# A change to a kernel

A Trainium2 kernel in raw Bass. Each change is traced through the code before it is run; then its result is given, and at the end why.

## The inputs

From the reference program:

~~~python
kernel_name = 'mk_decoder_preln_d1_seqx_r4_f5f559'
~~~

The reference program's inputs, by name, type and shape:

~~~text
x: float32 [4, 512, 512]
ctx_2048: float32 [4, 512, 512]
L0_attn_Wq: float32 [512, 2048]
L0_attn_bq: float32 [2048]
L0_attn_Wk: float32 [512, 2048]
L0_attn_bk: float32 [2048]
L0_attn_Wv: float32 [512, 2048]
L0_attn_bv: float32 [2048]
L0_attn_Wo: float32 [2048, 512]
L0_attn_bo: float32 [512]
L0_xattn_gamma: float32 []
L0_ffn_w1: float32 [1365, 512]
L0_ffn_w3: float32 [1365, 512]
L0_ffn_w2: float32 [512, 1365]
~~~

## The kernel

This version passes the check below. Parts that the changes do not touch are left out, as marked.

~~~python
from collections import namedtuple
from contextlib import ExitStack
import concourse.bass as bass
from concourse import mybir
F32 = mybir.dt.float32
F32R = mybir.dt.float32r
I32 = mybir.dt.int32
ACT = mybir.ActivationFunctionType
ALU = mybir.AluOpType
AX = mybir.AxisListType.X
P = 128
B, T, C = 4, 512, 512
CK = C // P
TJ = T // P
NH, HG = 16, 4
GROUPS = NH // HG
PB = 2
PASSES = B // PB
EPS = 1e-5
SCALE_A = float(P) ** -0.5
XH, XD = 8, 64
SCALE_X = float(XD) ** -0.5
HID = int(2 * C * 4 / 3)
HC = -(-HID // P)
HP = HC * P
KAPPA = 64.0
WP = 105
WS = HID * C // WP // GROUPS
# ... lines 29 to 35 stand in the diff
def ternary_steps(j):
    return [k // 2 for k in range(max(0, SLOTS * j - CK + 1), SLOTS * j + 3 * CK) if k % 2 == 0 and k // 2 < TERNARY]
# ... lines 38 to 64 left out
A = {key: n for n, key in enumerate(attention_tiles())}
# ... lines 66 to 76 left out
def split(u):
    return u + 1 - sum(v <= u for v in T_PAIR)
Mem = namedtuple("Mem", "x1d kd vd qst kh kl vts pe_x pxh pxl x2 s t r ring")
PLACES = (0, 1, 2, 3, 4, 5, 8, 6, 7)
FIRST_STEP = (-2, 6, 15, 24)
def early_step(g, place):
    order = PLACES if g in (1, 2) else range(2 * CK)
    if place not in order:
# ... lines 85 to 97 stand in the diff
    pe.matmul(out, wh, xl, start=False, stop=False, skip_group_check=shared)
    return pe.matmul(out, wl, xh, start=False, stop=stop, skip_group_check=shared)
def decoder_block(nc, x, ctx, wk, wq, wo, wvt, bk, bq, bv_col, bo, gamma, w1t, w3t, w2t, out):
    x1_dram = nc.dram_tensor("x1_scratch", [B, T, C], F32, kind="Internal").ap()
    stat_dram = nc.dram_tensor("stat_scratch", [B, T, 2], F32, kind="Internal").ap()
# ... lines 103 to 106 left out
    stack = ExitStack()
    with stack:
        def sem(name):
            return stack.enter_context(nc.semaphore(name))
        s = {}
        for name in (
# ... lines 113 to 122 left out
            "xmx", "xrinv", "xpn", "pxh", "x3n", "x3h", "link_b",
            "tanh", "gate_sp", "gate_dve", "gate_pool", "y", "y_out",
        ):
            s[name] = sem("s_" + name)
        ident = stack.enter_context(nc.sbuf_tensor("ident", [P, P], F32))
        wsum = stack.enter_context(nc.sbuf_tensor("wsum", [P, 3, GROUPS], F32))
# ... lines 129 to 137 stand in the diff
        mx, nmx = (stack.enter_context(nc.sbuf_tensor(n, [P, 2, 4], F32)) for n in ("mx", "nmx"))
        rs, rinv = (stack.enter_context(nc.sbuf_tensor(n, [P, GROUPS, 2, 4], F32)) for n in ("rs", "rinv"))
        bank = [stack.enter_context(nc.psum_tensor(f"bank{i}", [P, 512], F32)) for i in range(8)]
# ... lines 141 to 146 left out
        def region():
            mem, used = ExitStack(), [0]
            def put(name, at, shape, dt=F32):
                if at > used[0]:
                    mem.enter_context(nc.sbuf_tensor(name + "_gap", [P, (at - used[0]) // 4], F32))
                size = 4
                for n in shape[1:]:
                    size *= n
                used[0] = at + size
                return mem.enter_context(nc.sbuf_tensor(name, shape, dt))
            return mem, put
# ... lines 158 to 160 left out
        bst_b = stack.enter_context(nc.sbuf_tensor("bst_b", [P, TJ, 6], F32))
        mv_b = stack.enter_context(nc.sbuf_tensor("mv_b", [P, TJ, 2], F32))
        rstd_b, ntmp_b, nvar_b = (stack.enter_context(nc.sbuf_tensor(n, [P, TJ], F32)) for n in ("rstd_b", "ntmp_b", "nvar_b"))
        KB = 1024
        mem, put = region()
# ... lines 166 to 173 left out
        pth, ptl = put("pth", 128 * KB, [P, 2, 512], F32R), put("ptl", 132 * KB, [P, 2, 512], F32R)
        yh, yl = put("yh", 136 * KB, [P, PB, CK, C], F32R), put("yl", 152 * KB, [P, PB, CK, C], F32R)
        rh, rl = put("rh", 168 * KB, [P, CK, 2, 512], F32R), put("rl", 184 * KB, [P, CK, 2, 512], F32R)
        xacc = put("xacc", 200 * KB, [P, PB, TJ, C])
        rowb = put("rowb", 216 * KB, [P, 2, 512])
        mem.close()
        mem, put = region()
# ... lines 181 to 185 left out
        mem, put = region()
        wraw, wlow = put("wraw", 0, [WP, 3, WT]), put("wlow", 12 * KB, [WP, WT])
        xnf = [put(f"xnf{i}", (16 + 8 * i) * KB, [P, TJ, C]) for i in range(PB)]
        mem.close()
        mem, put = region()
        early = Mem(
            kd=put("e_kd", 120 * KB, [P, 2, C]), x1d=put("e_x1d", 124 * KB, [P, 2, C]), vd=put("e_vd", 128 * KB, [P, C]), qst=put("e_qst", 160 * KB, [P, 2, C], F32R),
            kh=put("e_kh", 164 * KB, [P, 2, C], F32R), kl=put("e_kl", 172 * KB, [P, 2, C], F32R),
            vts=put("e_vts", 176 * KB, [P, 4, CK, P], F32R), pe_x=put("e_pe_x", 184 * KB, [P, 4, C]),
            pxl=put("e_pxl", 192 * KB, [P, CK, C], F32R), x2=put("e_x2", 200 * KB, [P, TJ, C]),
            pxh=put("e_pxh", 208 * KB, [P, CK, C], F32R),
# ... lines 197 to 202 stand in the diff
        vts = put("vts", 56 * KB, [P, 4, CK, P], F32R)
        pe_x = put("pe_x", 64 * KB, [P, 4, C])
        pxh, pxl = put("pxh", 72 * KB, [P, CK, C], F32R), put("pxl", 80 * KB, [P, CK, C], F32R)
        x2res = put("x2res", 88 * KB, [P, TJ, C])
        x1d, kd = put("x1d", 96 * KB, [P, 2, C]), put("kd", 100 * KB, [P, 2, C])
        qst, kh = put("qst", 104 * KB, [P, 2, C], F32R), put("kh", 108 * KB, [P, 2, C], F32R)
# ... lines 209 to 215 left out
        main = Mem(x1d=x1d, kd=kd, vd=vd, qst=qst, kh=kh, kl=kl, vts=vts, pe_x=pe_x, pxh=pxh, pxl=pxl, x2=x2,
                   s=bank[0:2], t=bank[2:4], r=bank[4], ring=2)
# ... lines 218 to 248 left out
        S_TILES = 4 * XH
        V_TILES = XH // 2
# ... lines 251 to 264 stand in the diff
            if n < 0 or n >= S_TILES:
                return range(0)
# ... lines 267 to 277 left out
        def sp_head(sp, m, b, h):
            slot, n = h % 2, b * XH + h
            if h >= 2 or b > 0:
                sp.wait_ge(s["ql"], n - 1)
                gate(sp, "sp")
            if h % 2 == 0 and b > 0:
                if h or b > 1:
                    sp.wait_ge(s["t_ready"], t_v(b, h - 2) + 1 if h else t_v(b - 1, XH - 2) + 1)
                sp.dma_start(m.vd[:], rows(ctx, b)[XD * h:XD * (h + 2), :]).then_inc(s["vd_in"], 16)
            for half in range(2):
                part = slice(XD * half, XD * (half + 1))
                sp.dma_start(m.x1d[part, slot, :], rows(x1_dram, b)[XD * h:XD * (h + 1), :]).then_inc(s[f"x1d_in{slot}"], 16)
                sp.dma_start(m.kd[part, slot, :], rows(ctx, b)[XD * h:XD * (h + 1), :]).then_inc(s[f"kd_in{slot}"], 16)
        def sp_values_early(sp, h):
            if h:
                sp.wait_ge(s["a_ready"], A["V", h // 2 - 1] + 1)
            else:
                sp.wait_ge(s["a_ready"], A["R", PASSES - 2, GROUPS - 1, CK - 1, 1] + 1)
            sp.dma_start(early.vd[:], ctx[0][XD * h:XD * (h + 2), :]).then_inc(s["vd_in"], 16)
        def sp_stats(sp, b):
            if b > 0:
                sp.wait_ge(s["xq"], b * XH)
            for half in range(2):
                sp.dma_start(stx[XD * half:XD * (half + 1)], rows(stat_dram, b).rearrange("(h p) c -> p h c", p=XD)).then_inc(s["st_in"], 16)
        def sp_rows(sp, b, f):
            if b is not None:
# ... lines 304 to 306 left out
                sp_head(sp, main, b, 0)
                sp_head(sp, main, b, 1)
            if f is not None:
                for t in range(TJ):
                    sp.wait_ge(s["y"], 1 + f * TJ + (t + 1))
# ... lines 312 to 324 stand in the diff
                sp.wait_ge(s[f"x1_out{b}"], 16)
            full = HC - 1
            sp.dma_start(w2[:, 0:full, :].bitcast(F32), wq_dram[2][0:full * P, :].rearrange("(c p) n -> p c n", p=P)).then_inc(s["w2_in"], 16)
            sp.dma_start(w2[0:chunk_rows(full), full, :].bitcast(F32), wq_dram[2][full * P:HID, :]).then_inc(s["w2_in"], 16)
        def sp_w13(sp, w):
            if w == 0:
                sp.wait_ge(s["a_ready"], A["M", PASSES - 1, GROUPS - 1, CK - 1, PB - 1] + 1)
                for v in range(3):
                    sp.wait_ge(s[f"w_stored{v}"], 16 * (TERNARY // 3))
            else:
                sp.wait_ge(s["wal_pool"], wal_pool(PASSES, 0))
                sp.wait_ge(s["wbl"], CK * load(PASSES, 0))
            sp.dma_start(w13[:, w].bitcast(F32), wq_dram[w].rearrange("(c p) n -> p c n", p=P)).then_inc(s["w_in"], 16)
# ... lines 338 to 357 stand in the diff
            sp_rows(sp, None, B - 2)
            sp_rows(sp, None, B - 1)
            sp.wait_ge(s["y_out"], 1 + 16 * TJ * B)
            sp.wait_ge(s["gate_dve"], B)
            sp.wait_ge(s["gate_pool"], B * S_TILES)
            sp.wait_ge(s["gate_sp"], 1)
        def pe_vt(pe, m, b, h):
            pe.wait_ge(s["vd_in"], b * 16 * V_TILES + 16 * (h // 2 + 1))
            pe_wait(pe, "t_free", t_v(b, h), m.ring)
            tb = m.t[t_v(b, h) % 2]
# ... lines 368 to 388 left out
        def pe_ret(pe, m, b, h, half):
            n = b * XH + h
            pe.wait_ge(s["t_free"], t_p(b, h, 2 * half + 1) + 1)
# ... lines 392 to 437 left out
        def pe_turn(pe, b, f, nxt):
            for h in range(XH):
                for q in range(4):
# ... lines 441 to 447 left out
                            pe_ret(pe, main, b, h - 1, 0)
# ... lines 449 to 455 stand in the diff
                pe_ret(pe, main, b, XH - 2, 1)
# ... lines 457 to 494 left out
        def act_vt(act, m, b, h):
            tb, high, low = v_tile(m, b, h)
            act.wait_ge(s["t_ready"], t_v(b, h) + 1)
# ... lines 498 to 524 left out
        def act_turn(act, b, f, nxt):
            for n in range(S_TILES):
# ... lines 527 to 530 left out
                if b is not None:
# ... lines 532 to 538 stand in the diff
                if f is not None:
# ... lines 540 to 556 left out
        def dve_q(dve, m, b, h):
# ... lines 558 to 561 left out
            dve.tensor_scalar(m.x1d[:, slot, :], m.x1d[:, slot, :], stx[:, h, 0:1], stx[:, h, 1:2],
                              ALU.subtract, ALU.mult).then_inc(s["xq"], 1)
        def dve_vt(dve, m, b, h):
            tb, high, low = v_tile(m, b, h)
            dve.wait_ge(s["vth"], (b - 1) * V_TILES + (h // 2 + 1))
            dve.tensor_tensor(low, tb, high.bitcast(F32), ALU.subtract).then_inc(s["t_free"], 1)
        def dve_px(dve, m, b, h, q):
            tb = m.t[t_p(b, h, q) % 2][:].rearrange("p (c n) -> p c n", n=P)
            dve.wait_ge(s["pxh"], b * S_TILES + (4 * h + q + 1))
            dve.tensor_tensor(m.pxl[:, :, q * P:(q + 1) * P], tb, m.pxh[:, :, q * P:(q + 1) * P].bitcast(F32),
                              ALU.subtract).then_inc(s["t_free"], 1)
# ... lines 573 to 578 left out
        def dve_ret(dve, m, b, h):
# ... lines 580 to 583 left out
            if h == 0:
                dve.wait_ge(s["x2_in"], b * 16 + 16)
            dve.tensor_tensor(dst, dst, m.r[0:XD, :], ALU.add).then_inc(s["r_half"], 1)
            dve.wait_ge(s["r_half"], n + 1)
            dve.tensor_tensor(dst, dst, m.r[XD:P, :], ALU.add).then_inc(s["r_free"], 1)
# ... lines 589 to 591 left out
        def dve_up(dve, f, piece):
# ... lines 593 to 595 left out
            if w == 0:
                dve.wait_ge(s["tanh"], n + 1)
                dve.wait_ge(s["u1_free"], 1 + n)
                dve.scalar_tensor_tensor(uu[0:m, :], th[0:m, :], 1.0, u_bank[0][0:m, :], ALU.add, ALU.mult).then_inc(s["u0_free"], 1)
            else:
# ... lines 601 to 603 left out
                dve.scalar_tensor_tensor(gf[0:m, :], uu[0:m, :], wscale[0:m, 0:1], u_bank[1][0:m, :], ALU.mult, ALU.mult).then_inc(s["u1_free"], 1)
# ... lines 605 to 621 stand in the diff
            gate(dve, "dve")
            for t in range(TJ):
# ... lines 624 to 632 stand in the diff
            tb = x3_bank(b, t)[:].rearrange("p (c n) -> p c n", n=P)
            dve.wait_ge(s["x3h"], b * TJ + (t + 1))
            dve.tensor_tensor(x3l[:, :, t * P:(t + 1) * P], tb, x3h[:, :, t * P:(t + 1) * P].bitcast(F32),
                              ALU.subtract).then_inc(s["t_free"], 1)
        def dve_turn(dve, b, f, nxt, between=None):
            for n in range(S_TILES):
# ... lines 639 to 646 left out
                if b is not None:
                    if h:
# ... lines 649 to 655 stand in the diff
                    if q == 3 and h >= 4 and h % 2 == 0:
# ... lines 657 to 688 left out
            if b is not None:
                for t in range(2, TJ):
# ... lines 691 to 698 stand in the diff
            pool.wait_ge(s["kh"], n + 1)
            pool.tensor_tensor(m.kl[:, slot, :], m.kd[:, slot, :], m.kh[:, slot, :].bitcast(F32), ALU.subtract).then_inc(s["kl"], 1)
            pool.wait_ge(s["qh"], n + 1)
            pool.wait_ge(s["kl"], n + 1)
            pool.tensor_tensor(m.qst[XD:P, slot, :], m.x1d[XD:P, slot, :], m.qst[XD:P, slot, :].bitcast(F32), ALU.subtract).then_inc(s["ql"], 1)
            pool.wait_ge(s["ql"], n + 1)
        def pool_prob(pool, m, b, h, q):
            pool.wait_ge(s["xrinv"], b * S_TILES + (4 * h + q + 1))
            gate(pool, "pool")
            pool.tensor_scalar(m.pe_x[:, q, :], m.pe_x[:, q, :], xri[:, q:q + 1], gam[:], ALU.mult, ALU.mult).then_inc(s["xpn"], 1)
        def pool_keep(pool, f, t):
            pool.wait_ge(s["x3n"], (f + 1) * TJ)
            pool.wait_ge(s["y_out"], 1 + f * (16 * TJ))
            pool.tensor_copy(x2res[:, t, :], x2[:, t, :]).then_inc(s["x2_kept"], 1)
        def pool_up(pool, f, piece):
            i, w = piece // 2, piece % 2
            if w:
                m = chunk_rows(i)
                pool.wait_ge(s["gh2"], f * HC + (i + 1))
                pool.tensor_tensor(gtl[0:m, i, :], gf[0:m, :], gth[0:m, i, :].bitcast(F32), ALU.subtract).then_inc(s["gl2"], 1)
        def pool_turn(pool, b, f, nxt):
            for n in range(S_TILES):
                h, q = n // 4, n % 4
                if b is not None:
                    if n:
                        pool_prob(pool, main, b, (n - 1) // 4, (n - 1) % 4)
# ... lines 725 to 731 stand in the diff
            if b is not None:
# ... lines 733 to 744 left out
        def sp_rows_in(sp, p, i):
            one, two = halves(x[PB * p + i])
            sp.dma_start(xnf[i][:, 0:2], one).then_inc(s[f"xn_a{i}"], 16)
            sp.dma_start(xnf[i][:, 2:4], two).then_inc(s[f"xn_b{i}"], 16)
        def sp_slot_a(sp, p, step):
            wait_raw_a_free(sp, p, step)
            src = wk[step] if step < GROUPS else wo[step - GROUPS]
            sp.dma_start(raw_a[:], src.rearrange("(c p) n -> p c n", p=P)).then_inc(s["raw_a"], 16)
        def sp_slot_b(sp, p, step):
            if p or step:
                sp.wait_ge(s["wbl"], CK * load(p, step))
            src = wq[step].rearrange("(c p) n -> p c n", p=P) if step < GROUPS else wvt[step - GROUPS]
            sp.dma_start(raw_b[:], src).then_inc(s["raw_b"], 16)
# ... lines 758 to 760 left out
        def sp_x(sp, p, i):
# ... lines 762 to 765 left out
            sp.dma_start(xacc[:, i], x[PB * p + i].rearrange("(p j) c -> p j c", j=TJ)).then_inc(s["x_in"], 16)
        def sp_x1_data(sp, p, i):
            sp.wait_ge(s["out_free"], out_index(p, GROUPS - 1, i, HG - 1) + 1)
            b = PB * p + i
            sp.dma_start(x1_dram[b].rearrange("(p j) c -> p j c", j=TJ), xacc[:, i]).then_inc(s[f"x1_out{b}"], 16)
        def sp_x1_stat(sp, p, i):
            b = PB * p + i
            sp.wait_ge(s["x1_ready"], b + 1)
            sp.dma_start(stat_dram[b].rearrange("(p j) c -> p j c", j=TJ), stat[:, i]).then_inc(s[f"st_out{b}"], 16)
# ... lines 775 to 787 left out
        def sp_scores(sp, p):
# ... lines 789 to 803 left out
            sp.dma_start(rowb[:, 0, :], bo.rearrange("(a n) -> a n", a=1).to_broadcast([P, C])).then_inc(s["bo_in"], 16)
# ... lines 805 to 807 left out
        def sp_early_start(sp):
# ... lines 809 to 812 left out
            sp.wait_ge(s["ptl"], GROUPS * (PASSES - 1))
# ... lines 814 to 817 left out
            sp.dma_start(early.x2[:], x1_dram[0].rearrange("(t p) c -> p t c", p=P)).then_inc(s["x2_in"], 16)
        def sp_early_end(sp):
            sp.wait_ge(s["r_free"], XH)
            sp.dma_start(x1_dram[0].rearrange("(t p) c -> p t c", p=P), early.x2[:]).then_inc(s["x2_out"], 16)
# ... lines 822 to 830 left out
        def sp_scores_early(sp):
# ... lines 832 to 834 left out
            sp_row_k(sp, p, 1)
# ... lines 836 to 842 stand in the diff
            sp_row_k(sp, p, 2)
            sp_head(sp, early, 0, 4)
            sp_row_q(sp, p, 2)
            sp_head(sp, early, 0, 5)
            sp_slot_b(sp, p, 2)
            sp_values_early(sp, 4)
            sp_head(sp, early, 0, 6)
# ... lines 850 to 855 stand in the diff
            sp_slot_a(sp, p, GROUPS)
            sp_slot_b(sp, p, GROUPS)
            sp.wait_ge(s["wadd_b"], wadd_b(p, GROUPS))
            sp.dma_start(rowb[:, 0, :], bo.rearrange("(a n) -> a n", a=1).to_broadcast([P, C])).then_inc(s["bo_in"], 16)
        def sp_values(sp, p):
            if p == 0:
                sp.wait_ge(s["a_ready"], A["M", 0, GROUPS - 1, CK - 1, PB - 1] + 1)
                for step in range(3):
                    sp_ternary_in(sp, step)
            for j in range(GROUPS):
# ... lines 866 to 871 left out
                if p and j == 0:
                    sp_early_end(sp)
# ... lines 874 to 879 stand in the diff
                        if 3 <= step + 2 < TERNARY:
# ... lines 881 to 891 left out
        def _(sp):
# ... lines 893 to 918 left out
        def pe_gram(pe, p, i):
            for c in range(CK):
# ... lines 921 to 930 left out
                mm.then_inc(s["a_ready"], 1)
# ... lines 932 to 1056 left out
        def pe_y_early(pe):
            last = XH - 1
# ... lines 1059 to 1101 left out
        def pe_values(pe, p):
            for j in range(GROUPS):
# ... lines 1104 to 1111 left out
                last, further = j == GROUPS - 1, p + 1 < PASSES
# ... lines 1113 to 1120 left out
        def _(pe):
# ... lines 1122 to 1175 left out
        def act_t(act, p, g):
            for pr in range(2):
                act.wait_ge(s["att_ready"], (pair(0, g, pr) if p == 0 else pair(1, 0, pr)) + 1)
                if p:
                    act.wait_ge(s["ptl"], GROUPS * (p - 1) + g + 1)
                    act.wait_ge(s["ql"], XH)
                act.activation(ptf[:, g, pr, :], late_bank(pr)[:], ACT.Copy).then_inc(s["att_free"], 1)
        def act_t_early(act, g, pr):
            u = A["T", g, pr]
            act.wait_ge(s["a_ready"], u + 1)
# ... lines 1186 to 1192 left out
        def act_v_early(act, g):
            tb, high, low = v_tile_early(g)
            act.wait_ge(s["a_ready"], A["V", g] + 1)
# ... lines 1196 to 1223 left out
                act_split_b(act, p, g + 1)
        def act_early_rows(act, n):
# ... lines 1226 to 1232 stand in the diff
            h, q = divmod(n, 4)
            act_exp(act, early, 0, h, q)
# ... lines 1235 to 1272 left out
        def act_y_early(act):
            p, last = PASSES - 1, XH - 1
# ... lines 1275 to 1289 left out
        def act_values(act, p):
            for j in range(GROUPS):
                last, further = j == GROUPS - 1, p + 1 < PASSES
# ... lines 1293 to 1323 left out
        def _(act):
# ... lines 1325 to 1338 left out
        def make_link(dve, name, chain):
            def link(ins):
                chain[0] += 1
# ... lines 1342 to 1366 stand in the diff
        def dve_gram(dve, p, i):
            for c in range(CK):
# ... lines 1369 to 1373 left out
        def dve_row_q(dve, g):
            dve.wait_ge(s["row_q"], 32 * g)
            dve.scalar_tensor_tensor(rowq[:, 0, :], rowq[:, 0, :], 1.0 / KAPPA, rowq[:, 1, :],
                                     ALU.mult, ALU.subtract).then_inc(s["row_sum"], 1)
        def dve_add(dve, p, g, slot, c):
            raw, name = {"a": (raw_a, "wadd_a"), "b": (raw_b, "wadd_b")}[slot]
            dve.wait_ge(s[f"raw_{slot}"], 16 * (load(p, g) + 1))
            dve.tensor_tensor(raw[:, c, :], raw[:, c, :], rowb[:, 0, :], ALU.add).then_inc(s[name], 1)
# ... lines 1382 to 1385 left out
        def dve_bias_v(dve, p, j):
# ... lines 1387 to 1389 left out
            dve.scalar_tensor_tensor(dv[:], bvc[:, HG * j:HG * (j + 1)], 1.0 / KAPPA, raw_b[:, :, 0],
                                     ALU.mult, ALU.subtract).then_inc(s["dv"], 1)
        def dve_split_a(dve, p, g):
            for c in range(2):
                dve.wait_ge(s["wah"], CK * load(p, g) + c + 1)
                dve.tensor_tensor(wal[:, c, :], raw_a[:, c, :], wah[:, c, :].bitcast(F32), ALU.subtract).then_inc(s["wal_dve"], 1)
        def dve_maxima(dve, p, g, prs=range(2)):
            for pr in prs:
# ... lines 1398 to 1401 left out
                dve.tensor_scalar(nmx[:, pr, :], mx[:, pr, :], -SCALE_A, None, ALU.mult).then_inc(s["nmx"], 1)
# ... lines 1403 to 1428 left out
        def dve_early_max(dve, n):
            h, q = divmod(n, 4)
            if q == 2 and h >= 2:
                dve_ret(dve, early, 0, h - 2)
            dve_max(dve, early, 0, h, q)
        def dve_v_early(dve, g):
# ... lines 1435 to 1442 stand in the diff
            p = PASSES - 1
            for g in range(GROUPS):
                for place in range(2 * CK):
                    c, i = divmod(place, PB)
                    n = early_step(g, place)
                    if n is not None:
                        if place or g == 0:
                            dve_early_rows(dve, n)
                        dve_early_rinv(dve, n)
# ... lines 1452 to 1462 stand in the diff
                        if place == 2:
                            dve_row(dve, link, p, g + 1, "a")
                        if 3 <= place < 3 + CK:
                            dve_add(dve, p, g + 1, "a", place - 3)
                    elif place == 2 * CK - 1:
                        dve_bias_v(dve, p, 0)
                    if place == 5:
                        dve_v_early(dve, g)
                        if early_step(g, 8) is not None:
# ... lines 1472 to 1478 stand in the diff
                else:
# ... lines 1480 to 1483 left out
        def dve_y_early(dve):
            p, last = PASSES - 1, XH - 1
# ... lines 1486 to 1496 left out
        def dve_out(dve, p, j, i, a):
# ... lines 1498 to 1503 left out
            q = a % 2 * PB + i
# ... lines 1505 to 1517 stand in the diff
                if j == 0 and not further:
                    dve_y_early(dve)
                else:
                    for c in range(CK):
                        dve_low(dve, yl[:, 0, c, :], yh[:, 0, c, :], A["Y", p, j, 0, c])
# ... lines 1523 to 1529 left out
                if not last:
                    dve_bias_v(dve, p, j + 1)
# ... lines 1532 to 1539 stand in the diff
                    dve_bias(dve, link, p + 1, 0, "a")
                    dve_split_a(dve, p + 1, 0)
                    dve_gram(dve, p + 1, 0)
                for a in range(HG):
                    dve_out(dve, p, j, 0, a)
# ... lines 1545 to 1560 stand in the diff
                    dve_out(dve, p, j, 1, a)
                    if last:
                        dve_x1_tile(dve, link, p, 1, a)
                    dve_between(dve, link, p, j, 2 * CK + a)
                    if last and not further:
# ... lines 1566 to 1575 left out
        def dve_ternary(dve, step):
            q, w = divmod(step, 3)
            dve.wait_ge(s[f"w_raw{w}"], 16 * (q + 1))
            if step:
                dve.wait_ge(s["w_q"], step)
            dve.tensor_scalar(wlow[:], wraw[:, w, :], wthr[0:WP, 1, w:w + 1], None, ALU.is_lt).then_inc(s["w_low"], 1)
            dve.wait_ge(s["w_low"], step + 1)
            dve.scalar_tensor_tensor(wraw[:, w, :], wraw[:, w, :], wthr[0:WP, 0, w:w + 1], wlow[:],
# ... lines 1584 to 1611 stand in the diff
            dve_gram(dve, 0, 1)
# ... lines 1613 to 1618 left out
        def pool_rows(pool, p, i):
            for j in range(TJ):
                pool.wait_ge(s["ph"], TJ * (PB * p + i) + j + 1)
                pool.tensor_tensor(pl[:, i, j, :], xnf[i][:, j, :], ph[:, i, j, :].bitcast(F32), ALU.subtract).then_inc(s["pl_pool"], 1)
        def pool_split_a(pool, p, step):
            for c in range(2 if step <= GROUPS else 0, CK):
                pool.wait_ge(s["wah"], CK * load(p, step) + c + 1)
                pool.tensor_tensor(wal[:, c, :], raw_a[:, c, :], wah[:, c, :].bitcast(F32), ALU.subtract).then_inc(s["wal_pool"], 1)
        def pool_split_b(pool, p, step, cs=range(CK)):
            for c in cs:
                pool.wait_ge(s["wbh"], CK * load(p, step) + c + 1)
                pool.tensor_tensor(wbl[:, c, :], raw_b[:, c, :], wbh[:, c, :].bitcast(F32), ALU.subtract).then_inc(s["wbl"], 1)
        def pool_matrix(pool, p, j):
            pool.wait_ge(s["pth"], GROUPS * p + j + 1)
            pool.tensor_tensor(ptl[:], ptf[:, j], pth[:].bitcast(F32), ALU.subtract).then_inc(s["ptl"], 1)
# ... lines 1634 to 1639 left out
        def pool_add(pool, p, g):
            pool.wait_ge(s["row_sum"], g)
            pool.wait_ge(s["raw_b"], 16 * (load(p, g) + 1))
            for c in range(CK):
                pool.tensor_tensor(raw_b[:, c, :], raw_b[:, c, :], rowq[:, 0, :], ALU.add).then_inc(s["wadd_b"], 1)
# ... lines 1645 to 1675 left out
        def pool_values(pool, p):
# ... lines 1677 to 1680 left out
            for j in range(GROUPS):
                last, further = j == GROUPS - 1, p + 1 < PASSES
# ... lines 1683 to 1695 left out
        def _(pool):
# ... lines 1697 to 1737 left out
~~~

## The check

Each version is built for the chip and then run in the instruction-level simulator with its race detector on. The run must end, and the outputs must be finite and agree with the reference within bounds. A version can fail by a data race, a semaphore race, a deadlock, NaN or inf, wrong values, a read of memory that it has not written, or a refusal by the build. The simulator fills memory that was never written with NaN and refuses most reads of bytes that still belong to an earlier tile. The race detector takes semaphore waits and drains, with what follows from them, as order. Queue order serves between TensorE's matmuls and transposes, except in the row-tile case below; on another engine it does not order a compute instruction's write after an earlier compute instruction's read, whatever the distance. It also counts as data races, when nothing orders them, two engines on one PSUM bank and 32-partition quadrant, reads included; two matmuls from different row tiles of one tiling mode into one bank and quadrant; and two Pool instructions in which different Q7 cores both read or both write the same 16 partitions, the cores being counted from each operand's start partition. A wait on an engine's compute instruction covers its earlier compute instructions. Most reads of SBUF or PSUM bytes last written under another tensor's name are refused, padding included.

## Change 1, to the kernel above

~~~diff
--- before.py
+++ after.py
@@ -29,7 +29,6 @@
 assert WP * WS * GROUPS == HID * C
 TANH_LAG, GATE_LAG = 1, 1
 RING_A = 4
-LN_PARTS = 3 + TJ
 WT = WS // 2
 TERNARY = 3 * HID * C // WP // WT
 SLOTS = 3 * CK + CK - 1
@@ -85,13 +84,20 @@
         return None
     n = FIRST_STEP[g] + order.index(place)
     return n if n >= 0 else None
-def newton_rsqrt(dve, link, y, tmp, v):
-    link(dve.tensor_scalar(v, v, EPS, None, ALU.add))
-    link(dve.tensor_scalar(tmp.bitcast(I32), v.bitcast(I32), 1, None, ALU.logical_shift_right))
-    link(dve.tensor_scalar(y.bitcast(I32), tmp.bitcast(I32), -1.0, float(0x5F3759DF), ALU.mult, ALU.add))
-    for _ in range(3):
+RSTD_STEPS = 1 + 12
+X1_STEPS = RSTD_STEPS + 2
+def newton_step(dve, link, y, tmp, v, k):
+    if k == 0:
+        link(dve.tensor_scalar(v, v, EPS, None, ALU.add))
+    elif k == 1:
+        link(dve.tensor_scalar(tmp.bitcast(I32), v.bitcast(I32), 1, None, ALU.logical_shift_right))
+    elif k == 2:
+        link(dve.tensor_scalar(y.bitcast(I32), tmp.bitcast(I32), -1.0, float(0x5F3759DF), ALU.mult, ALU.add))
+    elif k % 3 == 0:
         link(dve.tensor_tensor(tmp, y, y, ALU.mult))
+    elif k % 3 == 1:
         link(dve.scalar_tensor_tensor(tmp, tmp, -0.5, v, ALU.mult, ALU.mult))
+    else:
         link(dve.scalar_tensor_tensor(y, tmp, 1.5, y, ALU.add, ALU.mult))
 def three_passes(pe, out, wh, wl, xh, xl, start, stop, shared=False):
     pe.matmul(out, wh, xh, start=start, stop=False, skip_group_check=shared)
@@ -129,9 +135,9 @@
         wmean = stack.enter_context(nc.sbuf_tensor("wmean", [P, 3], F32))
         wthr = stack.enter_context(nc.sbuf_tensor("wthr", [P, 2, 3], F32))
         wscale = stack.enter_context(nc.sbuf_tensor("wscale", [P, 1], F32))
-        bst = stack.enter_context(nc.sbuf_tensor("bst", [P, TJ, 6], F32))
-        mvar = stack.enter_context(nc.sbuf_tensor("mvar", [P, TJ, 2], F32))
-        rstd, ntmp, nvar = (stack.enter_context(nc.sbuf_tensor(n, [P, TJ], F32)) for n in ("rstd", "ntmp", "nvar"))
+        bst = stack.enter_context(nc.sbuf_tensor("bst", [P, PB, TJ, 6], F32))
+        mvar = stack.enter_context(nc.sbuf_tensor("mvar", [P, PB, TJ, 2], F32))
+        rstd, ntmp, nvar = (stack.enter_context(nc.sbuf_tensor(n, [P, PB, TJ], F32)) for n in ("rstd", "ntmp", "nvar"))
         stat = stack.enter_context(nc.sbuf_tensor("stat", [P, PB, TJ, 2], F32))
         bvc = stack.enter_context(nc.sbuf_tensor("bvc", [P, NH], F32))
         dv = stack.enter_context(nc.sbuf_tensor("dv", [P, HG], F32))
@@ -197,6 +203,9 @@
             s=[bank[6]] * 2, t=[bank[7]] * 2, r=bank[3], ring=1)
         mem.close()
         mem, put = region()
+        x2back = put("x2back", 112 * KB, [P, TJ, C])
+        mem.close()
+        mem, put = region()
         w13 = put("w13", 0, [P, 2, CK, HID], F32R)
         vd, th = put("vd", 43 * KB, [P, C]), put("th", 45 * KB, [P, T])
         x2 = put("x2", 48 * KB, [P, TJ, C])
@@ -251,14 +260,16 @@
         T_TILES = V_TILES + 4 * XH + TJ
         U_PIECES = 2 * HC
         LINK_B = 2 + 1 + 12
-        def values_step(h, q):
-            return h % 4 == 0 and q == 1 or h % 4 == 2 and q == 0
+        def kept(f):
+            return 16 + f * TJ
+        def values_step(h):
+            return 4 * h + (h % 4 == 0)
         def t_v(b, h):
-            return b * T_TILES - V_TILES + (4 * (h - 1) + h // 2 + (2 if h % 4 == 0 else 1) if h else 0)
+            return b * T_TILES - V_TILES + max(0, values_step(h) - 3) + h // 2
         def t_p(b, h, q):
             if b == 0:
                 return 4 * h + q
-            return b * T_TILES - V_TILES + 4 * h + q + sum(t_v(b, v) < t_v(b, 0) + 4 * h + q + 1 + v // 2 for v in range(0, XH, 2))
+            return b * T_TILES - V_TILES + 4 * h + q + sum(values_step(v) < 4 * (h + 1) + q for v in range(0, XH, 2))
         def t_x3(b, t):
             return b * T_TILES + (4 * XH + t)
         def pieces(n):
@@ -312,13 +323,16 @@
                     sp.dma_start(rows(out, f)[t * P:(t + 1) * P, :], x2res[:, t, :]).then_inc(s["y_out"], 16)
             if b is not None:
                 sp_head(sp, main, b, 2)
-                sp.wait_ge(s["x2_kept"], b * TJ)
+                sp.wait_ge(s["x2_kept"], kept(b - 1))
                 sp.dma_start(main.x2[:], rows(x1_dram, b).rearrange("(t p) c -> p t c", p=P)).then_inc(s["x2_in"], 16)
                 for h in range(3, XH):
                     sp_head(sp, main, b, h)
         def sp_x2_back(sp):
-            sp.wait_ge(s["a_ready"], A["Y", PASSES - 1, GROUPS - 1, 0, CK - 1] + 1)
-            sp.dma_start(main.x2[:], x1_dram[0].rearrange("(t p) c -> p t c", p=P)).then_inc(s["x2_back"], 16)
+            sp.wait_ge(s["ptl"], GROUPS * (PASSES - 1) + 2)
+            sp.dma_start(x2back[:], x1_dram[0].rearrange("(t p) c -> p t c", p=P)).then_inc(s["x2_back"], 16)
+        def sp_x2_kept(sp):
+            sp.wait_ge(s["a_ready"], A["Y", PASSES - 1, GROUPS - 1, 1, CK - 1] + 1)
+            sp.dma_start(x2res[:], x1_dram[0].rearrange("(t p) c -> p t c", p=P)).then_inc(s["x2_kept"], 16)
         def sp_w2(sp):
             sp.wait_ge(s["out_ready"], PASSES * GROUPS * PB * HG)
             for b in range(B - PB, B):
@@ -338,20 +352,20 @@
         def stage_b_sp(sp):
             p = PASSES - 1
             sp_w13(sp, 1)
-            sp_x2_back(sp)
             sp.wait_ge(s["a_ready"], A["R", p, GROUPS - 1, CK - 1, 1] + 1)
             sp_stats(sp, 1)
             sp_head(sp, main, 1, 0)
             sp_head(sp, main, 1, 1)
+            sp.dma_start(main.x2[:], x1_dram[1].rearrange("(t p) c -> p t c", p=P)).then_inc(s["x2_in"], 16)
+            sp_x2_kept(sp)
             sp_x1_data(sp, p, 0)
-            sp_x1_stat(sp, p, 0)
             sp_x1_data(sp, p, 1)
             sp_head(sp, main, 1, 2)
             sp_w2(sp)
-            sp.wait_ge(s["x2_kept"], TJ)
-            sp.dma_start(main.x2[:], x1_dram[1].rearrange("(t p) c -> p t c", p=P)).then_inc(s["x2_in"], 16)
-            for h in range(3, XH):
+            for h in range(3, XH - 1):
                 sp_head(sp, main, 1, h)
+            sp_x1_stat(sp, p, 0)
+            sp_head(sp, main, 1, XH - 1)
             sp_x1_stat(sp, p, 1)
             for b in range(2, B):
                 sp_rows(sp, b, b - 2)
@@ -449,7 +463,7 @@
                     if f is not None:
                         for piece in pieces(4 * h + q):
                             pe_up(pe, f, piece)
-                    if b is not None and values_step(h, q):
+                    if b is not None and h % 2 == 0 and values_step(h) == 4 * h + q:
                         pe_vt(pe, main, b, h)
             if b is not None:
                 pe_pt(pe, main, b, XH - 1, 0)
@@ -532,7 +546,7 @@
                     if h:
                         act_px(act, main, b, h - 1, q)
                     act_exp(act, main, b, h, q)
-                    if values_step(h, q):
+                    if h % 2 == 0 and values_step(h) == n:
                         act_vt(act, main, b, h)
                     if q == 0 and h + 1 < XH:
                         act_prep(act, main, b, h + 1)
@@ -605,17 +619,29 @@
         def dve_y(dve, f, t):
             dve.wait_ge(s["y_ready"], f * TJ + (t + 1))
             if t == 0:
-                dve.wait_ge(s["x2_kept"], f * TJ + TJ)
+                dve.wait_ge(s["x2_kept"], kept(f))
             dve.scalar_tensor_tensor(x2res[:, t, :], y_bank[t % 2][:], wmean[:, 2:3], x2res[:, t, :],
                                      ALU.mult, ALU.add).then_inc(s["y"], 1)
-        def dve_moments_back(dve, t):
-            dve.wait_ge(s["x2_back"], 16)
-            dve.bn_stats(bst_b[:, t, :], x2[:, t, :])
+        def dve_back(dve, link, k):
+            if k < TJ:
+                if k == 0:
+                    dve.wait_ge(s["x2_back"], 16)
+                link(dve.bn_stats(bst_b[:, k, :], x2back[:, k, :]))
+            elif k == TJ:
+                for t in range(TJ):
+                    ins = dve.bn_aggr(mv_b[:, t, :], bst_b[:, t, :])
+                link(ins)
+                link(dve.tensor_copy(nvar_b[:], mv_b[:, :, 1]))
+            elif k < 2 * TJ:
+                for m in range(TJ * (k - TJ - 1), TJ * (k - TJ)):
+                    newton_step(dve, link, rstd_b[:], ntmp_b[:], nvar_b[:], m)
+            else:
+                dve_x3n(dve, 0, k - 2 * TJ, x2back)
         def dve_x3(dve, b, count):
             def link(ins):
                 count[0] += 1
                 ins.then_inc(s["link_b"], 1)
-                dve.wait_ge(s["link_b"], b * LINK_B + count[0])
+                dve.wait_ge(s["link_b"], (b - 1) * LINK_B + count[0])
             dve.wait_ge(s["r_free"], b * XH + XH)
             i = dve.bn_stats(bst_b[:, TJ - 1, :], x2[:, TJ - 1, :])
             link(i)
@@ -624,9 +650,10 @@
                 i = dve.bn_aggr(mv_b[:, t, :], bst_b[:, t, :])
             link(i)
             link(dve.tensor_copy(nvar_b[:], mv_b[:, :, 1]))
-            newton_rsqrt(dve, link, rstd_b[:], ntmp_b[:], nvar_b[:])
+            for k in range(RSTD_STEPS - 1):
+                newton_step(dve, link, rstd_b[:], ntmp_b[:], nvar_b[:], k)
             assert count[0] == LINK_B, count
-        def dve_x3n(dve, b, t):
+        def dve_x3n(dve, b, t, x2=x2):
             dve.wait_ge(s["t_ready"], t_x3(b, 0))
             dve.tensor_scalar(pe_x[:, t, :], x2[:, t, :], mv_b[:, t, 0:1], rstd_b[:, t:t + 1], ALU.subtract, ALU.mult).then_inc(s["x3n"], 1)
         def dve_x3l(dve, b, t):
@@ -649,7 +676,7 @@
                         dve_px(dve, main, b, h - 1, q)
                     if n:
                         dve_rinv(dve, main, b, (n - 1) // 4, (n - 1) % 4)
-                    if values_step(h, q):
+                    if h % 2 == 0 and values_step(h) == n:
                         dve_vt(dve, main, b, h)
                     if q == 0 and h + 1 < XH:
                         dve_q(dve, main, b, h + 1)
@@ -691,8 +718,9 @@
                     dve_x3l(dve, b, t)
         def stage_b_dve(dve, link):
             def attention_rest(n):
-                if n in (6, 10):
-                    dve_x1(dve, link, PASSES - 1, 1, n == 10)
+                i, k = divmod(n - 1, X1_STEPS)
+                if 0 <= i < PB:
+                    dve_x1(dve, link, PASSES - 1, i, k)
             turns(lambda b, f, nxt: dve_turn(dve, b, f, nxt, attention_rest if f == 0 else None))
         def pool_prep(pool, m, b, h):
             n, slot = b * XH + h, h % 2
@@ -725,7 +753,7 @@
                     if q == 0 and h + 1 < XH:
                         pool_prep(pool, main, b, h + 1)
                 if f is not None:
-                    if n < TJ:
+                    if f and n < TJ:
                         pool_keep(pool, f, n)
                     for piece in pieces(n - GATE_LAG):
                         pool_up(pool, f, piece)
@@ -836,7 +864,6 @@
             sp_slot_b(sp, p, 1)
             sp_row_q(sp, p, 1)
             sp_head(sp, early, 0, 2)
-            sp_x1_stat(sp, p - 1, 1)
             sp_head(sp, early, 0, 3)
             sp_values_early(sp, 2)
             sp_slot_a(sp, p, 2)
@@ -850,6 +877,7 @@
             sp_slot_a(sp, p, 3)
             sp_row_k(sp, p, 3)
             sp_row_q(sp, p, 3)
+            sp_x1_stat(sp, p - 1, 1)
             sp_head(sp, early, 0, 7)
             sp_slot_b(sp, p, 3)
             sp_values_early(sp, 6)
@@ -874,6 +902,8 @@
                     sp_x(sp, p, 1)
                     sp_x(sp, p, 0)
                     sp_w13(sp, 0)
+                if p and j == 1:
+                    sp_x2_back(sp)
                 if p == 0:
                     for step in ternary_steps(j):
                         sp_ternary_out(sp, step)
@@ -1226,7 +1256,6 @@
             h, q = divmod(n, 4)
             if n == 4:
                 act.wait_ge(s["x1_out1"], 16)
-                act.wait_ge(s["x1_ready"], PB)
             if h:
                 act_px(act, early, 0, h - 1, q)
         def act_early_step(act, n):
@@ -1342,25 +1371,32 @@
                 ins.then_inc(s[name], 1)
                 dve.wait_ge(s[name], chain[0])
             return link
-        def dve_stats(dve, link, src, part):
-            if part < 2:
-                for j in (2 * part, 2 * part + 1):
-                    link(dve.bn_stats(bst[:, j, :], src[:, j, :]))
+        def dve_moments_in(dve, link, p, i, half):
+            dve.wait_ge(s[("xn_a", "xn_b")[half] + str(i)], 16 * (p + 1))
+            for j in (2 * half, 2 * half + 1):
+                ins = dve.bn_stats(bst[:, i, j, :], xnf[i][:, j, :])
+            link(ins)
+        def dve_aggregate(dve, link, i):
+            for j in range(TJ):
+                ins = dve.bn_aggr(mvar[:, i, j, :], bst[:, i, j, :])
+            link(ins)
+        def dve_rstd(dve, link, i, k):
+            if k == 0:
+                link(dve.tensor_copy(nvar[:, i], mvar[:, i, :, 1]))
             else:
-                for j in range(TJ):
-                    link(dve.bn_aggr(mvar[:, j, :], bst[:, j, :]))
-                link(dve.tensor_copy(nvar[:], mvar[:, :, 1]))
-                newton_rsqrt(dve, link, rstd[:], ntmp[:], nvar[:])
-        def dve_normalise(dve, link, p, i, part):
-            if part < 2:
-                dve.wait_ge(s[("xn_a", "xn_b")[part] + str(i)], 16 * (p + 1))
-            if part < 3:
-                dve_stats(dve, link, xnf[i], part)
-            else:
-                j = part - 3
-                link(dve.tensor_scalar(xnf[i][:, j, :], xnf[i][:, j, :], mvar[:, j, 0:1], rstd[:, j:j + 1],
-                                       ALU.subtract, ALU.mult))
-                dve.tensor_scalar(xnf[i][:, j, 0:1], xnf[i][:, j, 0:1], KAPPA, None, ALU.add).then_inc(s["xn"], 1)
+                newton_step(dve, link, rstd[:, i], ntmp[:, i], nvar[:, i], k - 1)
+        def dve_normalise(dve, link, i, j):
+            link(dve.tensor_scalar(xnf[i][:, j, :], xnf[i][:, j, :], mvar[:, i, j, 0:1], rstd[:, i, j:j + 1],
+                                   ALU.subtract, ALU.mult))
+            dve.tensor_scalar(xnf[i][:, j, 0:1], xnf[i][:, j, 0:1], KAPPA, None, ALU.add).then_inc(s["xn"], 1)
+        def dve_rows(dve, link, p, i):
+            for half in range(2):
+                dve_moments_in(dve, link, p, i, half)
+            dve_aggregate(dve, link, i)
+            for k in range(RSTD_STEPS):
+                dve_rstd(dve, link, i, k)
+            for j in range(TJ):
+                dve_normalise(dve, link, i, j)
         def dve_low(dve, dst, high, u):
             dve.wait_ge(s["a_hi"], split(u))
             dve.tensor_tensor(dst, a_bank(u)[:], high.bitcast(F32), ALU.subtract).then_inc(s["a_free"], 1)
@@ -1435,8 +1471,10 @@
             tb, high, low = v_tile_early(g)
             dve.wait_ge(s["a_hi"], split(A["V", g]))
             dve.tensor_tensor(low, tb, high.bitcast(F32), ALU.subtract).then_inc(s["a_free"], 1)
-        def dve_early_values(dve, n):
+        def dve_early_values(dve, link, n):
             h, q = divmod(n, 4)
+            if 0 <= n - 1 < X1_STEPS:
+                dve_x1(dve, link, PASSES - 2, 1, n - 1)
             if q == 0 and h + 1 < XH:
                 dve_q(dve, early, 0, h + 1)
         def dve_scores_early(dve, link):
@@ -1452,11 +1490,9 @@
                         dve_early_max(dve, n)
                     dve_low(dve, ml[:, c % 2, i, :], mh[:, c % 2, i, :], A["M", p, g, c, i])
                     if n is not None:
-                        dve_early_values(dve, n)
+                        dve_early_values(dve, link, n)
                     if g == 0 and place == 0:
                         dve_q(dve, early, 0, 0)
-                    if g == 0 and place < 2:
-                        dve_x1(dve, link, p - 1, 1, place)
                     if place == 1 and g:
                         dve_shares(dve, p, g - 1)
                     if g + 1 < GROUPS:
@@ -1472,7 +1508,7 @@
                             dve_early_rows(dve, early_step(g, 8))
                             dve_early_rinv(dve, early_step(g, 8))
                             dve_early_max(dve, early_step(g, 8))
-                            dve_early_values(dve, early_step(g, 8))
+                            dve_early_values(dve, link, early_step(g, 8))
                 dve_split_a(dve, p, g + 1)
                 if g + 1 < GROUPS:
                     dve_early_rows(dve, early_step(g + 1, 0))
@@ -1505,13 +1541,24 @@
             dve.scalar_tensor_tensor(xacc[:, i, a, :], late_bank(n)[:], rinv[:, j, a // 2, q:q + 1], xacc[:, i, a, :],
                                      ALU.mult, ALU.add).then_inc(s["out_free"], 1)
         def dve_between(dve, link, p, j, n):
-            if p == 0:
-                k = SLOTS * j + n
-                part = (k - 1) // 2 - SLOTS // 2 + 1
-                if k % 2 == 0 and k // 2 < TERNARY:
-                    dve_ternary(dve, k // 2)
-                elif k % 2 and 0 <= part < PB * LN_PARTS:
-                    dve_normalise(dve, link, p + 1, part // LN_PARTS, part % LN_PARTS)
+            k = SLOTS * j + n
+            if p == 0 and k % 2 == 0 and k // 2 < TERNARY:
+                dve_ternary(dve, k // 2)
+            elif p == 0 and k % 2:
+                dve_next_rows(dve, link, (k - SLOTS + 2) // 2)
+        def dve_next_rows(dve, link, part):
+            if 0 <= part < 4:
+                dve_moments_in(dve, link, 1, part // 2, part % 2)
+            elif part in (4, 5):
+                dve_aggregate(dve, link, part - 4)
+            elif part == 7:
+                for k in range(0, RSTD_STEPS // 2):
+                    dve_rstd(dve, link, slice(0, PB), k)
+            elif part == 8:
+                for k in range(RSTD_STEPS // 2, RSTD_STEPS):
+                    dve_rstd(dve, link, slice(0, PB), k)
+            elif 9 <= part < 9 + PB * TJ:
+                dve_normalise(dve, link, (part - 9) // TJ, (part - 9) % TJ)
         def dve_values(dve, link, p):
             for j in range(GROUPS):
                 last, further = j == GROUPS - 1, p + 1 < PASSES
@@ -1532,8 +1579,8 @@
                 for c in range(CK):
                     dve_low(dve, yl[:, 1, c, :], yh[:, 1, c, :], A["Y", p, j, 1, c])
                     dve_between(dve, link, p, j, c)
-                    if last and not further and c + 1 < CK:
-                        dve_moments_back(dve, c)
+                    if j and not further:
+                        dve_back(dve, link, CK * (j - 1) + c)
                 if last and not further:
                     dve_q(dve, main, 1, 0)
                 if last and further:
@@ -1545,16 +1592,9 @@
                     if last:
                         dve_x1_tile(dve, link, p, 0, a)
                     dve_between(dve, link, p, j, CK + a)
-                    if last and not further and a == 0:
-                        dve_x3(dve, 0, [0])
-                    elif last and not further:
-                        dve_x3n(dve, 0, a - 1)
-                if last:
-                    dve_x1(dve, link, p, 0, 0)
-                    dve_x1(dve, link, p, 0, 1)
-                if last and not further:
-                    dve_x3n(dve, 0, TJ - 1)
                 if last and further:
+                    for k in range(X1_STEPS):
+                        dve_x1(dve, link, p, 0, k)
                     dve_bias(dve, link, p + 1, 0, "b")
                     dve_gram(dve, p + 1, 1)
                 for a in range(HG):
@@ -1584,28 +1624,25 @@
                                      ALU.is_gt, ALU.subtract).then_inc(s["w_q"], 1)
         def dve_x1_tile(dve, link, p, i, a):
             dve.wait_ge(s["out_free"], out_index(p, GROUPS - 1, i, a) + 1)
-            link(dve.bn_stats(bst[:, a, :], xacc[:, i, a, :]))
-        def dve_x1(dve, link, p, i, part):
-            if part == 0:
-                for j in range(TJ):
-                    link(dve.bn_aggr(mvar[:, j, :], bst[:, j, :]))
-                link(dve.tensor_copy(nvar[:], mvar[:, :, 1]))
-            else:
-                newton_rsqrt(dve, link, rstd[:], ntmp[:], nvar[:])
-                link(dve.tensor_copy(stat[:, i, :, 0], mvar[:, :, 0]))
-                dve.tensor_scalar(stat[:, i, :, 1], rstd[:], SCALE_X, None, ALU.mult).then_inc(s["x1_ready"], 1)
+            link(dve.bn_stats(bst[:, i, a, :], xacc[:, i, a, :]))
+        def dve_x1(dve, link, p, i, k):
+            if k == 0:
+                dve_aggregate(dve, link, i)
+            elif k <= RSTD_STEPS:
+                dve_rstd(dve, link, i, k - 1)
+            elif k == X1_STEPS - 1:
+                link(dve.tensor_copy(stat[:, i, :, 0], mvar[:, i, :, 0]))
+                dve.tensor_scalar(stat[:, i, :, 1], rstd[:, i], SCALE_X, None, ALU.mult).then_inc(s["x1_ready"], 1)
                 dve.wait_ge(s["x1_ready"], PB * p + i + 1)
         @block.vector
         def _(dve):
             credit(dve, "dve")
             link = make_link(dve, "link", chain)
-            for part in range(LN_PARTS):
-                dve_normalise(dve, link, 0, 0, part)
+            dve_rows(dve, link, 0, 0)
             for j in range(TJ):
                 dve.wait_ge(s["ph"], j + 1)
                 dve.tensor_tensor(pl[:, 0, j, :], xnf[0][:, j, :], ph[:, 0, j, :].bitcast(F32), ALU.subtract).then_inc(s["pl_dve"], 1)
-            for part in range(LN_PARTS):
-                dve_normalise(dve, link, 0, 1, part)
+            dve_rows(dve, link, 0, 1)
             dve_gram(dve, 0, 0)
             dve_bias(dve, link, 0, 0, "a")
             dve_split_a(dve, 0, 0)
~~~

### Trace

1. Hunks in order.
- `LN_PARTS` is removed. `newton_rsqrt` becomes `newton_step` (k = 0..11), with `RSTD_STEPS` 13 and `X1_STEPS` 15.
- `bst`, `mvar`, `rstd`, `ntmp` and `nvar` gain a `PB` axis.
- New `x2back` at 112 KB (8 KB).
- `kept(f)` is new; `values_step`, `t_v` and `t_p` are rewritten.
- SP: `x2_kept` threshold; `sp_x2_back` waits `ptl` and fills `x2back`; `sp_x2_kept` fills `x2res`; stage B order changes.
- PE, ACT and DVE guards use the new `values_step`.
- `dve_back` replaces `dve_moments_back` and `dve_x3(0)`. `link_b` is offset by b-1, and `dve_x3n` takes a source.
- `attention_rest` is spread over n. `pool_keep` runs only for f > 0.
- `sp_x1_stat(p - 1, 1)` moves, and ACT loses a wait on `x1_ready`.
- Statistics are split up; `dve_next_rows` and `dve_x1(k)` are new.

2. Newton order. k = 0, 1, 2 are the seed. k = 3, 6, 9 square, k = 4, 7, 10 multiply and k = 5, 8, 11 update y: three iterations in the old order. `dve_rstd` uses k = 0 for the copy and 1..12 for the steps, 13 in all. `dve_x3` runs `range(12)` and counts 2 + 1 + 12 = 15 = `LINK_B`. Values hold.

3. Do the tile numbers move? `values_step` gives 1, 8, 17, 24 for h = 0, 2, 4, 6, the same places as the old predicate. Old `t_v` offsets are 0, 6, 16, 24; new ones are 0, 5+1 = 6, 14+2 = 16, 21+3 = 24. For `t_p`, v = 2 counts when 4h+q > 4 in both versions and v = 4 when 4h+q > 13 in both. The three engines guard with `h % 2 == 0`. No number changes.

4. `x2_kept` counts. The DMA gives 16, and `pool_keep` f = 1 brings 20. `dve_y` waits `kept(0)` = 16 and `kept(1)` = 20. `sp_rows(2, 0)` waits `kept(1)` = 20, so x2 of batch 1 is copied before batch 2 overwrites it. The pool's f = 1 copies wait for `x3n` >= 8 and for `y_out` >= 65, which comes after the first DMA's consumers. No lower threshold is waited with mixed increments.

5. Rows for pass 1. Odd k gives part (k-13)/2: k = 13 is part 0, k = 27 is part 7, k = 31 is part 9, and k = 45 is part 16, which is n = 0 of j = 3. `dve_x1_tile` first writes `bst[:, 0]` in the out phase, n >= 4. Thus mvar and rstd are consumed before the x1 statistics reuse them. Aggregates (parts 4, 5) precede part 7, and both halves of `rstd` are done by part 8. `slice(0, PB)` gives equal [P, 2, 4] shapes. Only the last `bn_aggr` is linked, and a wait on it covers the earlier ones.

6. Early x1. `FIRST_STEP` gives steps 0..5, 6..14, 15..23 and 24..31, each once, so n = 1..15 run all 15 parts and `x1_ready` reaches 2 at n = 15. Does SP deadlock on the moved `sp_x1_stat`? The next line, `sp_head(sp, early, 0, 7)`, already waits `ql` >= 6, the preparation of head 5 at step 16, which is later still. SP therefore blocks no longer than that.

7. ACT lost `x1_ready` >= 2 before writing `early.pxh` at 208 KB, the bytes of `xacc[:, 1]`. `x1_out1` still orders the DMA reader. The DVE reader is `bn_stats` in pass 0; ACT's later work hangs on DVE signals issued after it (the early maxima, the lows), and a wait covers earlier instructions of that engine. The remaining `dve_x1` steps do not read `xacc`.

8. Stage B x1: divmod(n-1, 15) gives i = 0 for n = 1..15 and i = 1 for n = 16..30. `sp_x1_stat(p, 0)` comes after head 6 and needs n = 15. Head 7 is wanted at n = 24. `bst[:, 0]` and `bst[:, 1]` are separate, so neither is lost meanwhile. It progresses.

9. `x2back` reads. For j = 1..3, k = 4(j-1)+c. k = 0..3 are statistics, k = 4 aggregates, k = 5, 6, 7 take m = 0..11, and k = 8..11 are `dve_x3n(t = 0..3)`. The first read waits `x2_back` >= 16. The DMA waits `ptl` >= 6, so `ptf` groups 0 and 1 of pass 1 have been read; at 4 KB a group they fit 112 to 120 KB. The DRAM source was written by `sp_early_end`; SP issues the load of `xacc[:, 0]` over `early.x2` before this one, and the wait on `x2_out` lies in left-out lines.

10. `pe_x` (64 KB) is now written during the Y1 tiles of j = 3. `x2` (48 KB) is loaded after the last R, while the old version loaded the same bytes after Y0 of j = 3. DVE handles Y0, then Y1, so the write follows the PE reads of Y0. The printed R waits already admit the main head loads. `x2res` waits for the last Y1 tile.

11. Could a main tensor at 112 KB, perhaps `kl`, be written while `x2back` is read? `pool_prep` writes `kl` after `kh`, while `dve_q(main, 1, 0)` comes after the last `x3n`. The address of `kl` and the waits of `act_prep` are left out. This stays an open risk, not a shown fault.

12. Forecast: counts, order and reuse hold in the printed lines. The riskiest new access is the DMA into `x2back` and its late reads; `sp.wait_ge(s["ptl"], GROUPS * (PASSES - 1) + 2)` and the wait on `x2_back` close its front side. A pass is expected, with a race at its far side as the main alternative.

Verdict before the run: it passes the check (chance of passing: 66 in 100).

### Result

The version deadlocked.

~~~text
DeadlockException: Deadlock detected!
simulate(): machine quiescent with 5 timeline(s) still parked — deadlock:
  Core 0: SP is stuck at I-628 (EventSemaphore, just after kernel.py:323): s_gate_dve (Sem207) is 3 and must be >= 4. Everything found on this core that adds to it has run; DVE I-12364 (EventSemaphore, just before kernel.py:650) is the last in program order.
  Core 0: DVE is stuck at I-13520 (EventSemaphore, just after kernel.py:623): barrier_Pool_Activation_PE_DVE_SP_release (Sem97) is 0 and must be >= 1. PL I-13525 (EventSemaphore) would add 4, but comes 1 instruction after I-13524, where PL is stuck.
  Core 0: PL is stuck at I-13524 (EventSemaphore, just after kernel.py:746): barrier_Pool_Activation_PE_DVE_SP_gather (Sem96) is 3 and must be >= 4. SP I-13521 (Drain) would add 1, but comes 2 instructions after I-628, where SP is stuck.
  Core 0: ACT is stuck at I-13516 (EventSemaphore, just after kernel.py:534): barrier_Pool_Activation_PE_DVE_SP_release (Sem97) is 0 and must be >= 1. PL I-13525 (EventSemaphore) would add 4, but comes 1 instruction after I-13524, where PL is stuck.
  Core 0: PE is stuck at I-13518 (EventSemaphore, just after kernel.py:442): barrier_Pool_Activation_PE_DVE_SP_release (Sem97) is 0 and must be >= 1. PL I-13525 (EventSemaphore) would add 4, but comes 1 instruction after I-13524, where PL is stuck.
~~~

## Trying a fix

SP waits for `s_gate_dve` >= 4, finds 3, and nothing that adds to it is left. The other four engines are in the closing barrier, which lacks only SP. SP's wait is `sp.wait_ge(s["gate_dve"], B)`, with B = 4. The only printed `gate(dve, "dve")` stands in `dve_x3`, just before the `bn_aggr` loop, where the message puts the last increment. Before the change `dve_x3` ran for batches 0 to 3. The change deletes `dve_x3(dve, 0, [0])` and hands batch 0 to `dve_back`, which has no gate, so three increments remain. The repair must leave the threshold no higher than the total. Batch 0 no longer takes the gated path, so the closing wait should ask for B - 1; a gate in `dve_back` would add an instruction that serves only this count.

~~~diff
--- before.py
+++ after.py
@@ -373,5 +373,5 @@
             sp_rows(sp, None, B - 1)
             sp.wait_ge(s["y_out"], 1 + 16 * TJ * B)
-            sp.wait_ge(s["gate_dve"], B)
+            sp.wait_ge(s["gate_dve"], B - 1)
             sp.wait_ge(s["gate_pool"], B * S_TILES)
             sp.wait_ge(s["gate_sp"], 1)
~~~

The message shows 3 reached with every contributor run, so a threshold of 3 is met and still waits for all remaining DVE gates. SP already passed `y_out`, and `gate_pool` keeps its B * S_TILES calls, so the closing barrier should complete. No data access or earlier order changes. The remaining risk is what the deadlock may have hidden: a wrong value in the batch 0 normalisation. A pass is likely. Chance of passing: 85 in 100.

The patched version passed the check.

The run confirms that with `B - 1` SP's wait ends, and that no value or race fault lay behind it; the patched version was not run on a chip. The patch cures the fault and gives up no part of the change and no printed overlap. The body of `gate` is left out, so the try's remark that another gate "serves only this count" is a guess. The printed lines show no other wait to mend.

## Why change 1 failed

A wait above the total of all increments never ends. The rule comes from the code and the message. The Trainium skill's page on debugging hangs lists an unsatisfiable semaphore wait among the usual causes, so a chip would hang as well (not run).

What kept the total right before the change was the batch 0 call, `dve_x3(dve, 0, [0])`, which brought its own gate along with the arithmetic.

The trace in hindsight. Step 2 is true as far as it goes but stops short. It counted the links of `dve_x3` as "2 + 1 + 12 = 15" but passed over the `gate(dve, "dve")` inside the same function. Step 9 then walked `dve_back` through k = 0 to 11 and checked its reads, without comparing its effects with those of the removed call. No step visited SP's closing wait. The claim in step 12 that "counts, order and reuse hold in the printed lines" is false: the count of `gate_dve` does not hold, and no step had taken it.

The printed code was enough. Besides the removed call, the offset in `(b - 1) * LINK_B` shows that `dve_x3` now starts at batch 1, which leaves B - 1 calls.

The recounts of the tile numbers, the `x2_kept` thresholds, the row parts, and the early and main x1 steps (steps 3, 4, 5, 6 and 8) agree with the printed code. The open risk in step 11 did not show: the patched version has the same `x2back` placement and reads and was accepted by the simulator, which settles nothing about a chip.

To carry over. When a change replaces a call by an inlined or spread-out version, list every semaphore increment and gate inside the removed call. Then recount each total against all its waits, including those at the end of the kernel.
